# A change to a kernel

A Trainium2 kernel in raw Bass. Each change is traced through the code before it is run; then its result is given, and at the end why.

## The inputs

From the reference program:

~~~python
kernel_name = 'mk_cond_resid_d1_seqx_r4_8c6c49'
_drawn_inputs = setup_inputs
def setup_inputs(seed: int=0):
    np.random.seed(seed)
    _w = jnp.asarray
    def _rec_inputs():
        import jax
        import jax.numpy as jnp
        _rk = jax.random.key(seed)
        x = -0.0002928 + 1 * jax.random.normal(jax.random.fold_in(_rk, 1), (64, 64, 256), jnp.float32)
        _lenS = 64 - jax.random.randint(jax.random.fold_in(_rk, 7), (64,), 0, max(1, 64 // 4) + 1, jnp.int32)
        _lenS2 = 64 - jax.random.randint(jax.random.fold_in(_rk, 8), (64,), 0, max(1, 64 // 4) + 1, jnp.int32)
        cond_256 = -0.106481 + 1.03144 * jax.random.normal(jax.random.fold_in(_rk, 11), (64, 64), jnp.float32)
        return (x, cond_256)
    x, cond_256 = _rec_inputs()
    def _L0_cond_setup():
        import jax, jax.numpy as jnp
        import numpy as np
        TOP_K = 2
        EPS = 1e-06
        B, S, H, G, E, M = (2, 512, 256, 64, 8, 512)
        key = jax.random.key(seed)
        ks = jax.random.split(key, 16)
        s_h = 1.0 / np.sqrt(H)
        s_g = 1.0 / np.sqrt(G)
        s_m = 1.0 / np.sqrt(M)
        return {'x': jax.random.normal(ks[0], (B, S, H), jnp.float32), 'genre_embed': jax.random.normal(ks[1], (B, 1, G), jnp.float32), 'rms_w': jnp.ones((H,), jnp.float32), 'wg_W': jax.random.normal(ks[2], (H, E), jnp.float32) * s_h, 'wg_b': jnp.zeros((E,), jnp.float32), 'gg_W': jax.random.normal(ks[3], (G, E), jnp.float32) * s_g, 'gg_b': jnp.zeros((E,), jnp.float32), 'W1': jax.random.normal(ks[4], (E, H, M), jnp.float32) * s_h, 'b1': jnp.zeros((E, M), jnp.float32), 'W2': jax.random.normal(ks[5], (E, M, M), jnp.float32) * s_m, 'b2': jnp.zeros((E, M), jnp.float32), 'W3': jax.random.normal(ks[6], (E, M, H), jnp.float32) * s_m, 'b3': jnp.zeros((E, H), jnp.float32)}
    _L0_cond_all = _L0_cond_setup()
    _L0_cond_in = {k: v for k, v in _L0_cond_all.items() if k in ('rms_w', 'wg_W', 'wg_b', 'gg_W', 'gg_b', 'W1', 'b1', 'W2', 'b2', 'W3', 'b3')}
    del _L0_cond_all
    return {'x': x, 'cond_256': cond_256, 'L0_cond_rms_w': _L0_cond_in['rms_w'], 'L0_cond_wg_W': _L0_cond_in['wg_W'], 'L0_cond_wg_b': _L0_cond_in['wg_b'], 'L0_cond_gg_W': _L0_cond_in['gg_W'], 'L0_cond_gg_b': _L0_cond_in['gg_b'], 'L0_cond_W1': _L0_cond_in['W1'], 'L0_cond_b1': _L0_cond_in['b1'], 'L0_cond_W2': _L0_cond_in['W2'], 'L0_cond_b2': _L0_cond_in['b2'], 'L0_cond_W3': _L0_cond_in['W3'], 'L0_cond_b3': _L0_cond_in['b3']}
def setup_inputs(seed=0):
    import zlib
    import numpy as np
    out = dict(_drawn_inputs(seed))
    spreads = {'L0_cond_rms_w': (1.0, 0.2),
     'L0_cond_wg_b': (0.0, 0.1),
     'L0_cond_gg_b': (0.0, 0.1),
     'L0_cond_b1': (0.0, 0.32),
     'L0_cond_b2': (0.0, 0.1),
     'L0_cond_b3': (0.0, 0.1)}
    factors = {}
    for name, (base, spread) in spreads.items():
        noise = np.random.default_rng([zlib.crc32(name.encode()), seed]).standard_normal(out[name].shape)
        drawn = base * np.exp(spread * noise) if base else spread * noise
        out[name] = jnp.asarray(drawn.astype(out[name].dtype))
    for name, factor in factors.items():
        out[name] = (out[name] * factor).astype(out[name].dtype)
    return out
~~~

## The kernel

This version passes the check below. Parts that the changes do not touch are left out, as marked.

~~~python
from contextlib import ExitStack
import concourse.bass as bass
from concourse import mybir
ALU = mybir.AluOpType
ACT = mybir.ActivationFunctionType
AX = mybir.AxisListType
RED = bass.bass_isa.ReduceOp
F32 = mybir.dt.float32
F16 = mybir.dt.float16
I32 = mybir.dt.int32
U32 = mybir.dt.uint32
P = 128
E = 8
H = 256
M = 512
N = 4096
J = N // P
G = 64
KH = H // P
KM = M // P
T = 256
SUB = T // P
TILES = (2 * N - E) // T + E
COLS = TILES * SUB
MAXT = N // T
RING = 3
GROUPS = TILES // RING
assert TILES % RING == 0
CHUNK = 2048
CHUNKS = 2 * E
WE = 2 * CHUNK
W1_AT, W3_AT, W2_AT = 0, KH * M, KH * M + KM * H
STAGES = 3
PRM = 12 + H
TOP_LOG = 15
WSCALE = float(2.0 ** 14)
EPS = 1e-6
FAR = 1 << 20
BATCH = 8
HALF = CHUNK // 2
EARLY = 8
FILL = 10
LATE = {i: FILL + i for i in range(CHUNKS - FILL)}
PEELED = 3 * RING
assert EARLY % 2 == 0 and FILL == EARLY + 2 and len(LATE) < PEELED
assert all(2 * e + 1 < FILL or 2 * e + 1 - FILL <= e - 2 for e in range(E))
GUEST = {3: ("hi", 6), 4: ("hi", 5), 5: ("lo", 5), 6: ("lo", 6)}
FIRST_STAGED = STAGES + len(GUEST)
SUMS_AFTER_BATCH = {2: 2, 5: 3}
OUT_AT = (2, 2, 2, 3, 4, 5, 6, 7)
WARM_START = 24
BIAS, MANT = 127, 23
VARIANCES_AT = (1, 2, 3, 4)
XT = 4
Q4 = J // 4
def build_moe(nc, x, small_in, cond_in, weights, b3, out):
    with ExitStack() as ctx:
        def sb(name, shape, dt):
            return ctx.enter_context(nc.sbuf_tensor(name, shape, dt))
        def sem(name):
            return ctx.enter_context(nc.semaphore(name))
        w_hi = sb("w_hi", [P, E * WE], F16)
        w_lo = sb("w_lo", [P, E * WE], F16)
        stage = sb("stage", [P, STAGES, CHUNK], F32)
        prm = sb("prm", [P, E, PRM], F32)
        area = sb("area", [P, J * H], F32)
        ident = sb("ident", [P, P], F32)
        tab_from = sb("tab_from", [P, COLS], I32)
# ... lines 69 to 71 left out
        cfrom = sb("cfrom", [P, RING, SUB], I32)
# ... lines 73 to 87 left out
        ssq = sb("ssq", [P, J], F32)
        var = sb("var", [P, J], F32)[:, :]
        rstd = sb("rstd", [P, J], F32)[:, :]
        wsq = sb("wsq", [P, E, 3], F32)
        fsq = sb("fsq", [P, E, 3], F32)
        ones32 = sb("ones32", [P, P], F32)
        act_bias = sb("act_bias", [P, 2], F32)
        expo = sb("expo", [P, E, 5], I32)
        scale = sb("scale", [P, E, 5], F32)
        inv_scale = sb("inv_scale", [P, E, 5], F32)
        bound = sb("bound", [P, E, 2], F32)
# ... lines 99 to 114 left out
        def take(cols):
            at[0] += cols
            return area[:, at[0] - cols:at[0]]
# ... lines 118 to 124 left out
        x_sb = area[:, :].rearrange("p (j h) -> p j h", j=J)
# ... lines 126 to 144 left out
        hot_r = take(BATCH * T).bitcast(F16).rearrange("p (r n c) -> p r n c", r=2, n=BATCH)
        hot_q = take(3 * BATCH * TILES).bitcast(F16).rearrange("p (r n v c) -> p r n v c", r=2, n=BATCH, v=3)
        assert at[0] <= J * H
        def chunk_scale(q, a):
            which = 2 if q % 2 else a
            return scale[:, q // 2, which:which + 1]
        def unread(first, n):
            return w_lo[:, first:first + n].bitcast(mybir.dt.bfloat16)
        xT = w_hi[:, E * WE - XT * 4 * 2 * P:].bitcast(F32).rearrange("p (r c) -> p r c", r=XT)
        gates_t = w_lo[0:E, 3 * WE:3 * WE + 2 * N].bitcast(F32)
        def staged(q):
            if q in GUEST:
                part, e = GUEST[q]
                return (w_hi if part == "hi" else w_lo)[:, e * WE:(e + 1) * WE].bitcast(F32)
            return stage[:, slot_of(q), :]
        def slot_of(q):
            return q if q < STAGES else (q - FIRST_STAGED) % STAGES
        def turn_of(q):
            return 1 if q < STAGES else 2 + (q - FIRST_STAGED) // STAGES
        def ej(ap):
            return ap.rearrange("p (e j) -> p e j", e=E)
        def je(ap):
            return ap.rearrange("p (e j) -> p j e", e=E)
        def by_half(table):
            return table[:, :].rearrange("p (t u) -> p u t", u=SUB)
# ... lines 170 to 173 left out
        bank = [ctx.enter_context(nc.psum_tensor(f"bank{b}", [P, 512], F32)) for b in range(8)]
        ps_gate, ps_genre = bank[6][:, 0:E * J], bank[7][:, 0:E]
        ps_sums, ps_whole = bank[7][:, 16:19], bank[7][:, 32:48]
# ... lines 177 to 184 left out
        s_w = [sem(f"s_w{c}") for c in range(STAGES)]
        s_out0 = sem("s_out0")
# ... lines 187 to 191 left out
        s_gmm = sem("s_gmm")
        s_gts = sem("s_gts")
        s_gate = sem("s_gate")
        s_ssq = sem("s_ssq")
# ... lines 196 to 198 left out
        s_wsq = sem("s_wsq")
        s_sum = sem("s_sum")
        s_act = sem("s_act")
        s_whole = sem("s_whole")
        s_pool = sem("s_pool")
        s_wsc = sem("s_wsc")
        s_whi = sem("s_whi")
        s_low_p = sem("s_low_p")
        s_low_v = sem("s_low_v")
        s_dve = sem("s_dve")
        s_diff = sem("s_diff")
        s_exp = sem("s_exp")
# ... lines 211 to 218 left out
        s_own = sem("s_own")
        s_idx = sem("s_idx")
        s_prm = sem("s_prm")
# ... lines 222 to 235 left out
        s_y32 = sem("s_y32")
        s_y = sem("s_y")
        s_add = sem("s_add")
        def by_gpsimd(q):
            return q < EARLY
        def lows(q):
            by_pool = 2 * min(q + 1, EARLY)
            return by_pool, 2 * (q + 1) - by_pool
        def wait_staged(engine, q):
            if q in GUEST:
                engine.wait_ge(s_guest[q - STAGES], 16)
            else:
                engine.wait_ge(s_w[slot_of(q)], 16 * turn_of(q))
        def wait_lows(engine, q):
            by_pool, by_dve = lows(q)
            engine.wait_ge(s_low_p, by_pool)
            if by_dve:
                engine.wait_ge(s_low_v, by_dve)
        block = ctx.enter_context(nc.Block())
        @block.sync
        def _(sp):
            for c in range(Q4):
                js = J // Q4
                if c == 1:
                    sp.dma_start(packed[:, :], small_in).then_inc(s_small, 16)
                sp.dma_start(area[:, c * js * H:(c + 1) * js * H],
                             x.rearrange("(p j) h -> p (j h)", p=P)[:, c * js * H:(c + 1) * js * H])\
                  .then_inc(s_x[c], 16)
            for q in range(CHUNKS):
                if q in GUEST:
                    if q == 6:
                        sp.wait_ge(s_ssq, J)
                    sp.dma_start(staged(q), weights[q]).then_inc(s_guest[q - STAGES], 16)
                else:
                    if q >= FIRST_STAGED:
                        wait_lows(sp, q - FIRST_STAGED if q < FIRST_STAGED + STAGES else q - STAGES)
                    sp.dma_start(staged(q), weights[q]).then_inc(s_w[slot_of(q)], 16)
                if q == STAGES - 1:
                    sp.dma_start(prm[:, :, 12:PRM], b3.unsqueeze(0).to_broadcast([P, E, H])).then_inc(s_b3, 16)
                for n, after in enumerate(OUT_AT):
                    if after == q:
                        rows = slice(n * N // len(OUT_AT), (n + 1) * N // len(OUT_AT))
                        sp.dma_start(out[rows, :], x[rows, :]).then_inc(s_out0, 16)
        @block.gpsimd
        def _(pool):
            chain = [0]
            def link(ins):
                chain[0] += 1
                ins.then_inc(s_pool, 1)
                pool.wait_ge(s_pool, chain[0])
# ... lines 286 to 302 left out
            def power_of_two(to, exponent, square):
                link(pool.tensor_scalar(exponent, square.bitcast(I32), -0.5 * 2.0 ** -MANT, 1.5 * BIAS,
                                        ALU.mult, ALU.add))
                return pool.tensor_scalar(to.bitcast(I32), exponent, float(TOP_LOG), 2.0 ** MANT, ALU.add, ALU.mult)
            def inverse(to, exponent):
                return pool.tensor_scalar(to.bitcast(I32), exponent, -2.0 ** MANT,
                                          (2.0 * BIAS - TOP_LOG) * 2.0 ** MANT, ALU.mult, ALU.add)
# ... lines 310 to 315 left out
            def parameters(first, n):
                es = slice(first, first + n)
                one, two = bound[:, es, 0], bound[:, es, 1]
                w1_sq, w2_sq = fsq[:, es, 0], fsq[:, es, 2]
                pool.wait_ge(s_wsc, first + n)
                link(pool.tensor_scalar(one, w1_sq, xmax4, None, ALU.mult))
                link(pool.tensor_tensor(one, one, whole[:, es], ALU.add))
                link(pool.tensor_tensor(two, one, w2_sq, ALU.mult))
                link(pool.tensor_tensor(two, two, whole[:, E + first:E + first + n], ALU.add))
                link(power_of_two(scale[:, es, 3:5], expo[:, es, 3:5], bound[:, es, :]))
                link(inverse(inv_scale[:, es, :], expo[:, es, :]))
                c1, c2, c3 = (prm[:, es, c] for c in range(3))
                s1, s3, s2, sh1, sh2 = (scale[:, es, c] for c in range(5))
                inv_s1, inv_s3, inv_s2, inv_sh1, inv_sh2 = (inv_scale[:, es, c] for c in range(5))
                pool.tensor_scalar(c1, sh1, inv_sx, None, ALU.mult)
                pool.tensor_tensor(c2, sh2, inv_sh1, ALU.mult)
                pool.tensor_tensor(c3, inv_sh2, inv_s3, ALU.mult)
                for at, sh in ((4, sh1), (8, sh2)):
                    bias = prm[:, es, at:at + 4]
                    link(pool.tensor_tensor(bias, bias, sh.unsqueeze(2).to_broadcast([P, n, 4]), ALU.mult))
                pool.tensor_tensor(c1, c1, inv_s1, ALU.mult)
                return pool.tensor_tensor(c2, c2, inv_s2, ALU.mult)
            def low_parts(q):
                for a in range(2):
                    at_w = q * CHUNK + a * HALF
                    pool.wait_ge(s_whi, 2 * q + a + 1)
                    pool.tensor_tensor(w_lo[:, at_w:at_w + HALF], staged(q)[:, a * HALF:(a + 1) * HALF],
                                       w_hi[:, at_w:at_w + HALF], ALU.subtract).then_inc(s_low_p, 1)
            def inverse_rms(c):
                pool.wait_ge(s_var, c + 1)
                js = slice(c * J // 4, (c + 1) * J // 4)
                pool.tensor_tensor(rstd[:, js], var[:, js], halves[:, js], ALU.pow).then_inc(s_pow, 1)
# ... lines 348 to 352 left out
            link(power_of_two(sx, xexpo, xmax_all))
            link(inverse(inv_sx, xexpo))
            pool.memset(prm[:, :, 3:4], 0.0).then_inc(s_sx, 1)
            for q in range(4):
                low_parts(q)
            pool.wait_ge(s_whole, 1)
            parameters(0, 2)
            for q in range(4, EARLY):
                low_parts(q)
            parameters(2, 2)
            def copy_columns(to, table, i, signal):
                pool.tensor_copy(to, table[:, bass.ds(i * SUB, SUB)]).then_inc(signal, 1)
            def gather(i, s, copied):
                pool.wait_ge(s_idx, copied)
                pool.sem_inc(s_own, 1)
                for u in range(SUB):
                    pool.indirect_dma_start(
                        out=xg[:, s, u, :], out_offset=None, in_=x,
                        in_offset=bass.IndirectOffsetOnAxis(ap=cfrom[:, s, u:u + 1].bitcast(U32), axis=0),
                    ).then_inc(s_xg[s], 16)
            def copy_parameters(i, s):
                e = pool.value_load(etile[0:1, bass.ds(i, 1)], min_val=0, max_val=E - 1)
                pool.tensor_copy(cprm[:, s, :], prm[:, :, :].rearrange("p e c -> p (e c)")
                                 [:, bass.ds(e * PRM, PRM)]).then_inc(s_prm, 1)
            def add_rows(i, s):
                for u in range(SUB):
                    pool.indirect_dma_start(
                        out=out, out_offset=bass.IndirectOffsetOnAxis(ap=cto[:, s, u:u + 1].bitcast(U32), axis=0),
                        in_=yb[:, s, u, :], in_offset=None, bounds_check=N - 1, oob_is_err=False,
                        compute_op=ALU.add,
                    ).then_inc(s_add, 16)
            def step(i, s, first=False, late=None, next2=True, next3=True):
                s2 = (s + 2) % RING
                copy_columns(cto[:, s, :], tab_to, i, s_idx)
                if next3:
                    pool.wait_ge(s_xp, i + 1)
                    copy_columns(cfrom[:, s, :], tab_from, i + 3, s_idx)
                    gather(i + 3, s, RING + 2 * i + 2)
                else:
                    last = TILES - RING
                    pool.wait_ge(s_idx, RING + 2 * last + (i - last) + 1)
                if late is not None and late % 2:
                    link(parameters(late // 2, 1))
                if next2:
                    copy_parameters(i + 2, s2)
                pool.wait_ge(s_y, 2 * i + 3)
                pool.sem_inc(s_own, 1)
                if not first:
                    pool.wait_ge(s_add, i * SUB * 16)
                    pool.sem_inc(s_own, 1)
                if next2:
                    copy_columns(cw[:, s2, :], tab_w, i + 2, s_cw)
                add_rows(i, s)
            pool.wait_ge(s_from, 1)
            for i in range(RING):
                copy_columns(cfrom[:, i, :], tab_from, i, s_idx)
                gather(i, i, i + 1)
            pool.wait_ge(s_tab, 1)
            pool.wait_ge(s_b3, 16)
            for i in range(2):
                copy_parameters(i, i)
                copy_columns(cw[:, i, :], tab_w, i, s_cw)
            link(parameters(EARLY // 2, 1))
            pool.wait_ge(s_out0, len(OUT_AT) * 16)
            for i in range(PEELED):
                step(i, i % RING, first=(i == 0), late=LATE.get(i))
            with pool.Fori(PEELED // RING, GROUPS - 1, 1) as g:
                for s in range(RING):
                    step(g * RING + s, s)
# ... lines 422 to 426 left out
        def _(act):
            act.dma_start(cond_g[:, :], cond_in).then_inc(s_small, 16)
            for j in range(J):
                if j % 4 == 0:
                    act.wait_ge(s_x[j // 4], 16)
                act.activation(unread(E * WE - (J - j) * H, H), x_sb[:, j, :], ACT.Square,
                               accum_out=ssq[:, j:j + 1]).then_inc(s_ssq, 1)
            chain = [0]
            def link(ins):
                chain[0] += 1
                ins.then_inc(s_act, 1)
                act.wait_ge(s_act, chain[0])
            def squares(q):
                wait_staged(act, q)
                if q % 2:
                    act.activation(unread(q * CHUNK, CHUNK), staged(q), ACT.Square,
                                   accum_out=wsq[:, q // 2, 2:3]).then_inc(s_wsq, 1)
                else:
                    for a in range(2):
                        act.activation(unread(q * CHUNK + a * HALF, HALF),
                                       staged(q)[:, a * HALF:(a + 1) * HALF], ACT.Square,
                                       accum_out=wsq[:, q // 2, a:a + 1]).then_inc(s_wsq, 1)
            def weight_scales(e):
                act.wait_ge(s_sum, e + 1)
                if e == 0:
                    act.activation(whole, ps_whole, ACT.Copy).then_inc(s_whole, 1)
                act.activation(fsq[:, e, :], ps_sums, ACT.Copy)
                link(act.activation(expo[:, e, 0:3], ps_sums.bitcast(I32), ACT.Identity,
                                    scale=-0.5 * 2.0 ** -MANT, bias=act_bias[:, 0:1]))
                link(act.activation(scale[:, e, 0:3].bitcast(I32), expo[:, e, 0:3], ACT.Identity,
                                    scale=2.0 ** MANT, bias=act_bias[:, 1:2]))
                act.sem_inc(s_wsc, 1)
            def high_parts(q):
                for a in range(2):
                    half = staged(q)[:, a * HALF:(a + 1) * HALF]
                    ins = act.activation(w_hi[:, q * CHUNK + a * HALF:q * CHUNK + (a + 1) * HALF], half, ACT.Copy,
                                         scale=chunk_scale(q, a))
                    if by_gpsimd(q):
                        ins = act.activation(half, half, ACT.Copy, scale=chunk_scale(q, a))
                    ins.then_inc(s_whi, 1)
            act.wait_ge(s_const, 8)
            for q in range(4):
                squares(q)
            for e in range(EARLY // 2):
                weight_scales(e)
                high_parts(2 * e)
                high_parts(2 * e + 1)
                if e == 0:
                    act.wait_ge(s_diff, 1)
                    act.activation(ex, cand_ex, ACT.Exp).then_inc(s_exp, 1)
                if 2 * e + 4 < FILL:
                    squares(2 * e + 4)
                    squares(2 * e + 5)
            weight_scales(EARLY // 2)
            def x_high(i):
                act.wait_ge(s_xp, i + 1)
                act.activation(xt_hi, ps_x[:, :], ACT.Copy, scale=sx).then_inc(s_xhi, 1)
            def activate(i, slot, layer):
                if layer == 0:
                    act.wait_ge(s_prm, i + 1)
                done, signal, to = ((s_l1, s_h1f, h1_32), (s_l2, s_h2f, h2_32))[layer]
                for b in range(2):
                    act.wait_ge(done, 2 * i + b + 1)
                    for a in range(2):
                        m = 2 * b + a
                        act.activation(to[:, m * T:(m + 1) * T], ps_h[layer][b][:, a * T:(a + 1) * T], ACT.Relu,
                                       bias=cprm[:, slot, 4 + 4 * layer + m:5 + 4 * layer + m],
                                       scale=cprm[:, slot, layer:layer + 1]).then_inc(signal, 1)
            def weigh(i, slot):
                act.wait_ge(s_y32, i + 2)
                act.wait_ge(s_cw, i + 1)
                for u in range(SUB):
                    act.activation(yb[:, slot, u, :], y32[:, u * H:(u + 1) * H], ACT.Copy,
                                   scale=cw[:, slot, u:u + 1]).then_inc(s_y, 1)
            def step(i, s, late=None, next1=True, next2=True):
                activate(i, s, 1)
                if next1:
                    activate(i + 1, (s + 1) % RING, 0)
                if next2:
                    x_high(i + 2)
                if late is not None:
                    late_chunk(late)
                weigh(i, s)
            def late_chunk(q):
                if q % 2 == 0:
                    weight_scales(q // 2)
                high_parts(q)
                if q + 2 < CHUNKS:
                    squares(q + 2)
            act.wait_ge(s_tab, 1)
            act.wait_ge(s_sx, 1)
            act.sem_inc(s_y, 1)
            x_high(0)
            high_parts(EARLY)
            squares(EARLY + 2)
            activate(0, 0, 0)
            x_high(1)
            high_parts(EARLY + 1)
            squares(EARLY + 3)
            for i in range(PEELED):
                step(i, i % RING, late=LATE.get(i))
            with act.Fori(PEELED // RING, GROUPS - 1, 1) as g:
                for s in range(RING):
                    step(g * RING + s, s)
# ... lines 531 to 534 left out
        def _(dve):
            chain = [0]
            def link(ins):
                chain[0] += 1
                ins.then_inc(s_dve, 1)
                dve.wait_ge(s_dve, chain[0])
            def low_parts(q):
                for a in range(2):
                    at_w = q * CHUNK + a * HALF
                    dve.wait_ge(s_whi, 2 * q + a + 1)
                    dve.scalar_tensor_tensor(
                        w_lo[:, at_w:at_w + HALF], staged(q)[:, a * HALF:(a + 1) * HALF],
                        chunk_scale(q, a), w_hi[:, at_w:at_w + HALF], ALU.mult, ALU.subtract)\
                        .then_inc(s_low_v, 1)
            dve.memset(ones8, 1.0)
            link(dve.memset(restart[:, :], 1.0))
            link(dve.memset(ej(restart[:, :])[:, :, 0:1], 0.0))
# ... lines 552 to 576 left out
                link(dve.tensor_tensor(rstd, rstd, rms_tmp, ALU.mult))
            def gates_out(jq):
                dve.wait_ge(s_gmm, 2 * jq + 2)
                dve.tensor_copy(gates_t[:, jq * 4 * P:(jq + 1) * 4 * P], bank[4 + jq % 2][0:E, :]).then_inc(s_gts, 1)
            for jq in range(Q4):
                for k in range(KH):
                    u = KH * jq + k
# ... lines 584 to 672 left out
            link(dve.tensor_copy(wsum, inv[:, :, 2, :]))
            link(dve.tensor_tensor(wsum, wsum, inv[:, :, 1, :], ALU.add))
            dve.tensor_scalar(by_half(tab_w), wsum, 1.0 / WSCALE, None, ALU.mult).then_inc(s_tab, 1)
            def x_low(i):
                dve.wait_ge(s_xhi, i + 1)
                dve.scalar_tensor_tensor(xt_lo, ps_x[:, :], sx, xt_hi, ALU.mult, ALU.subtract).then_inc(s_xs, 1)
            def split(i, layer):
                full, half_done, signal = ((s_h1f, s_h1h, s_h1), (s_h2f, s_h2h, s_h2))[layer]
                h, hi, lo = ((h1_32, h1_hi, h1_lo), (h2_32, h2_hi, h2_lo))[layer]
                for b in range(2):
                    cols = slice(b * 2 * T, (b + 1) * 2 * T)
                    dve.wait_ge(full, 4 * i + 2 * b + 2)
                    dve.tensor_copy(hi[:, cols], h[:, cols]).then_inc(half_done, 1)
                    dve.wait_ge(half_done, 2 * i + b + 1)
                    dve.tensor_tensor(lo[:, cols], h[:, cols], hi[:, cols], ALU.subtract).then_inc(signal, 1)
            def finish(i, slot):
                dve.wait_ge(s_l3, i + 1)
                dve.wait_ge(s_y, 2 * i + 1)
                dve.scalar_tensor_tensor(
                    y32.rearrange("p (u h) -> p u h", u=SUB), ps_y[:, :].rearrange("p (u h) -> p u h", u=SUB),
                    cprm[:, slot, 2:3], cprm[:, slot, 12:PRM].unsqueeze(1).to_broadcast([P, SUB, H]),
                    ALU.mult, ALU.add).then_inc(s_y32, 1)
            def step(i, s, late=None, next1=True, next2=True):
                split(i, 1)
                if next1:
                    split(i + 1, 0)
                if next2:
                    x_low(i + 2)
                if late is not None:
                    low_parts(late)
                finish(i, s)
            dve.wait_ge(s_sx, 1)
            dve.sem_inc(s_y32, 1)
            x_low(0)
            low_parts(EARLY)
            split(0, 0)
            x_low(1)
            low_parts(EARLY + 1)
            for i in range(PEELED):
                step(i, i % RING, late=LATE.get(i))
            with dve.Fori(PEELED // RING, GROUPS - 1, 1) as g:
                for s in range(RING):
                    step(g * RING + s, s)
# ... lines 716 to 719 left out
        def _(pe):
            def keep_busy(n, operand):
                for _ in range(n):
                    nc.tensor.matmul(bank[7][:, 0:operand.shape[-1]], operand[:, 0:P], operand, start=True, stop=True)
# ... lines 724 to 733 left out
            def gates(jq):
                if jq >= 2:
                    pe.wait_ge(s_gts, jq - 1)
                for k in range(KH):
                    u = KH * jq + k
                    pe.wait_ge(s_xts, u + 1)
                    nc.tensor.matmul(bank[4 + jq % 2][0:E, :], wgs[:, k, :], xT[:, u % XT, :],
                                     start=(k == 0), stop=(k == KH - 1)).then_inc(s_gmm, 1)
            def gates_back(jq):
                pe.wait_ge(s_gts, jq + 1)
                for j in range(4 * jq, 4 * jq + 4):
                    ins = nc.tensor.transpose(ps_gate[:, j * E:(j + 1) * E], gates_t[:, j * P:(j + 1) * P],
                                              ident[0:E, 0:E])
                return ins
            def weight_sums(e):
                pe.wait_ge(s_wsq, 3 * (e + 1))
                if e == 0:
                    pe.wait_ge(s_norm, 1)
                    nc.tensor.matmul(ps_whole, ones32[:, :], part, start=True, stop=True)
                else:
                    pe.wait_ge(s_wsc, e)
                nc.tensor.matmul(ps_sums, ones32[:, :], wsq[:, e, :], start=True, stop=True).then_inc(s_sum, 1)
            pe.wait_ge(s_const, 1)
            keep_busy(WARM_START, ones16[:, :])
            pe.wait_ge(s_cid, 1)
            transposes(0)
            pe.wait_ge(s_wgs, 1)
            nc.tensor.matmul(ps_genre, cond_s, ggw_s, start=True, stop=True).then_inc(s_genre, 1)
            for jq in range(1, Q4):
                transposes(jq)
                gates(jq - 1)
                if jq >= 2:
                    gates_back(jq - 2)
            weight_sums(0)
            gates(Q4 - 1)
            gates_back(Q4 - 2)
            gates_back(Q4 - 1).then_inc(s_gate, 1)
            pe.wait_ge(s_const, 8)
            pe.wait_ge(s_sel, 1)
            nc.tensor.matmul(ps_behind, behind[:, :], sel16, start=True, stop=True)
            nc.tensor.matmul(ps_total, ones16[:, :], sel16, start=True, stop=True).then_inc(s_cnt, 1)
            weight_sums(1)
            for b in range(2 * J // BATCH):
                pe.wait_ge(s_hot, b + 1)
                for n in range(BATCH):
# ... lines 779 to 786 left out
            def transpose_x(i, slot, turn):
                pe.wait_ge(s_xg[slot], turn * SUB * 16)
                if not (isinstance(i, int) and i == 0):
                    pe.wait_ge(s_xs, i)
                for k in range(KH):
                    for u in range(SUB):
                        ins = nc.tensor.transpose(ps_x[:, k * T + u * P:k * T + (u + 1) * P],
                                                  xg[:, slot, u, k * P:(k + 1) * P], ident[:, :])
                ins.then_inc(s_xp, 1)
            def weights_at(i):
                return pe.value_load(etile[0:1, bass.ds(i, 1)], min_val=0, max_val=E - 1) * WE
# ... lines 798 to 809 left out
            def layer1(i, w):
                if isinstance(i, int):
                    wait_lows(pe, 2 * min(i, E - 1) + 1)
                pe.wait_ge(s_xs, i + 1)
                layer(w, W1_AT, KH, (xt_hi, xt_lo), ps_h[0], s_l1)
            def layer2(i, w):
                pe.wait_ge(s_h1, 2 * i + 2)
                layer(w, W2_AT, KM, (h1_hi, h1_lo), ps_h[1], s_l2)
# ... lines 818 to 826 left out
                                wp[:, bass.ds(w + (W3_AT + k * H), H)],
                                start=(k == 0 and n == 0), stop=(k == KM - 1 and n == 2))
                ins.then_inc(s_l3, 1)
            def step(i, s, turn, next1=True, next2=True):
                w = weights_at(i)
                layer2(i, w)
                if next1:
                    layer1(i + 1, weights_at(i + 1))
                if next2:
                    transpose_x(i + 2, (s + 2) % RING, turn + (s + 2) // RING + 1)
                layer3(i, w)
            weight_sums(4)
            pe.wait_ge(s_tab, 1)
            transpose_x(0, 0, 1)
            layer1(0, weights_at(0))
            transpose_x(1, 1, 1)
            for i in range(PEELED):
                if i in (0, 2, 4):
                    weight_sums(5 + i // 2)
                step(i, i % RING, i // RING)
            wait_lows(pe, CHUNKS - 1)
            with pe.Fori(PEELED // RING, GROUPS - 1, 1) as g:
                for s in range(RING):
# ... lines 850 to 853 left out
def kernel(x, cond_256, L0_cond_rms_w, L0_cond_wg_W, L0_cond_wg_b, L0_cond_gg_W, L0_cond_gg_b,
# ... lines 855 to 880 left out
    args = [nc.dram_tensor(f"in_{name}", a.shape, F32, kind="ExternalInput").ap() for name, a in arrays.items()]
    out = nc.dram_tensor("out", (N, H), F32, kind="ExternalOutput").ap()
# ... lines 883 to 886 left out
~~~

## The check

Each version is built for the chip and then run in the instruction-level simulator with its race detector on. The run must end, and the outputs must be finite and agree with the reference within bounds. A version can fail by a data race, a semaphore race, a deadlock, NaN or inf, wrong values, a read of memory that it has not written, or a refusal by the build. The simulator fills memory that was never written with NaN and refuses most reads of bytes that still belong to an earlier tile.

## Change 1, to the kernel above

~~~diff
--- before.py
+++ after.py
@@ -38,16 +38,23 @@
 FAR = 1 << 20
 BATCH = 8
 HALF = CHUNK // 2
-EARLY = 8
-FILL = 10
-LATE = {i: FILL + i for i in range(CHUNKS - FILL)}
 PEELED = 3 * RING
-assert EARLY % 2 == 0 and FILL == EARLY + 2 and len(LATE) < PEELED
-assert all(2 * e + 1 < FILL or 2 * e + 1 - FILL <= e - 2 for e in range(E))
-GUEST = {3: ("hi", 6), 4: ("hi", 5), 5: ("lo", 5), 6: ("lo", 6)}
-FIRST_STAGED = STAGES + len(GUEST)
-SUMS_AFTER_BATCH = {2: 2, 5: 3}
-OUT_AT = (2, 2, 2, 3, 4, 5, 6, 7)
+EARLY = 5
+SQUARED = 12
+GUEST = {3: ("lo", 2), 4: ("lo", 3), 5: ("lo", 4), 6: ("lo", 5), 7: ("hi", 5), 8: ("lo", 6), 9: ("hi", 6),
+         10: ("lo", 7), 11: ("hi", 7)}
+RINGED = {0: (0, 1, None), 1: (1, 1, None), 2: (2, 1, None), 12: (0, 2, 0), 13: (1, 2, 1), 14: (2, 2, 2),
+          15: (0, 3, 12)}
+BEHIND = {5: 7, 6: 9, 7: 11}
+LOWS_AT = {0: (4, 5), 1: (6, 7), 2: (8, 9), 3: (10, 11, 12), 4: (13,), 5: (14, 15)}
+SQUARES_AT = {0: (12, 13), 1: (14,), 4: (15,)}
+HIGHS_AT = {2: 5, 3: 6, 5: 7}
+SUMS_AT = {2: 6, 5: 7}
+PARAMETERS_AT = {4: 6, 5: 7}
+assert max(LOWS_AT) < PEELED and sorted(GUEST | RINGED) == list(range(CHUNKS))
+assert all(2 * e + 1 in sum((LOWS_AT[i] for i in LOWS_AT if i <= e - 2), ()) for e in range(2, E))
+SUMS_AFTER_BATCH = {3: 4, 7: 5}
+OUT_PARTS = 8
 WARM_START = 24
 BIAS, MANT = 127, 23
 VARIANCES_AT = (1, 2, 3, 4)
@@ -88,10 +95,11 @@
         ssq = sb("ssq", [P, J], F32)
         var = sb("var", [P, J], F32)[:, :]
         rstd = sb("rstd", [P, J], F32)[:, :]
-        wsq = sb("wsq", [P, E, 3], F32)
+        wsq = sb("wsq", [P, E, 4], F32)
         fsq = sb("fsq", [P, E, 3], F32)
         ones32 = sb("ones32", [P, P], F32)
         act_bias = sb("act_bias", [P, 2], F32)
+        unread_late = sb("unread_late", [P, HALF], mybir.dt.bfloat16)
         expo = sb("expo", [P, E, 5], I32)
         scale = sb("scale", [P, E, 5], F32)
         inv_scale = sb("inv_scale", [P, E, 5], F32)
@@ -145,22 +153,18 @@
         hot_r = take(BATCH * T).bitcast(F16).rearrange("p (r n c) -> p r n c", r=2, n=BATCH)
         hot_q = take(3 * BATCH * TILES).bitcast(F16).rearrange("p (r n v c) -> p r n v c", r=2, n=BATCH, v=3)
         assert at[0] <= J * H
+        def unread(first, n):
+            return w_hi[:, first:first + n].bitcast(mybir.dt.bfloat16)
         def chunk_scale(q, a):
             which = 2 if q % 2 else a
             return scale[:, q // 2, which:which + 1]
-        def unread(first, n):
-            return w_lo[:, first:first + n].bitcast(mybir.dt.bfloat16)
         xT = w_hi[:, E * WE - XT * 4 * 2 * P:].bitcast(F32).rearrange("p (r c) -> p r c", r=XT)
-        gates_t = w_lo[0:E, 3 * WE:3 * WE + 2 * N].bitcast(F32)
+        gates_t = w_lo[0:E, 0:WE].bitcast(F32).rearrange("p (r c) -> p r c", r=4)
         def staged(q):
             if q in GUEST:
                 part, e = GUEST[q]
                 return (w_hi if part == "hi" else w_lo)[:, e * WE:(e + 1) * WE].bitcast(F32)
-            return stage[:, slot_of(q), :]
-        def slot_of(q):
-            return q if q < STAGES else (q - FIRST_STAGED) % STAGES
-        def turn_of(q):
-            return 1 if q < STAGES else 2 + (q - FIRST_STAGED) // STAGES
+            return stage[:, RINGED[q][0], :]
         def ej(ap):
             return ap.rearrange("p (e j) -> p e j", e=E)
         def je(ap):
@@ -203,8 +207,7 @@
         s_pool = sem("s_pool")
         s_wsc = sem("s_wsc")
         s_whi = sem("s_whi")
-        s_low_p = sem("s_low_p")
-        s_low_v = sem("s_low_v")
+        s_low = sem("s_low")
         s_dve = sem("s_dve")
         s_diff = sem("s_diff")
         s_exp = sem("s_exp")
@@ -236,21 +239,13 @@
         s_y32 = sem("s_y32")
         s_y = sem("s_y")
         s_add = sem("s_add")
-        def by_gpsimd(q):
-            return q < EARLY
-        def lows(q):
-            by_pool = 2 * min(q + 1, EARLY)
-            return by_pool, 2 * (q + 1) - by_pool
+        def wait_lows(engine, q):
+            engine.wait_ge(s_low, 2 * (q + 1))
         def wait_staged(engine, q):
             if q in GUEST:
                 engine.wait_ge(s_guest[q - STAGES], 16)
             else:
-                engine.wait_ge(s_w[slot_of(q)], 16 * turn_of(q))
-        def wait_lows(engine, q):
-            by_pool, by_dve = lows(q)
-            engine.wait_ge(s_low_p, by_pool)
-            if by_dve:
-                engine.wait_ge(s_low_v, by_dve)
+                engine.wait_ge(s_w[RINGED[q][0]], 16 * RINGED[q][1])
         block = ctx.enter_context(nc.Block())
         @block.sync
         def _(sp):
@@ -263,18 +258,17 @@
                   .then_inc(s_x[c], 16)
             for q in range(CHUNKS):
                 if q in GUEST:
-                    if q == 6:
-                        sp.wait_ge(s_ssq, J)
+                    if q == 11:
+                        sp.wait_ge(s_gmm, KH * Q4)
                     sp.dma_start(staged(q), weights[q]).then_inc(s_guest[q - STAGES], 16)
                 else:
-                    if q >= FIRST_STAGED:
-                        wait_lows(sp, q - FIRST_STAGED if q < FIRST_STAGED + STAGES else q - STAGES)
-                    sp.dma_start(staged(q), weights[q]).then_inc(s_w[slot_of(q)], 16)
-                if q == STAGES - 1:
+                    if RINGED[q][2] is not None:
+                        wait_lows(sp, RINGED[q][2])
+                    sp.dma_start(staged(q), weights[q]).then_inc(s_w[RINGED[q][0]], 16)
+                if q == SQUARED - 1:
                     sp.dma_start(prm[:, :, 12:PRM], b3.unsqueeze(0).to_broadcast([P, E, H])).then_inc(s_b3, 16)
-                for n, after in enumerate(OUT_AT):
-                    if after == q:
-                        rows = slice(n * N // len(OUT_AT), (n + 1) * N // len(OUT_AT))
+                    for n in range(OUT_PARTS):
+                        rows = slice(n * N // OUT_PARTS, (n + 1) * N // OUT_PARTS)
                         sp.dma_start(out[rows, :], x[rows, :]).then_inc(s_out0, 16)
         @block.gpsimd
         def _(pool):
@@ -335,12 +329,6 @@
                     link(pool.tensor_tensor(bias, bias, sh.unsqueeze(2).to_broadcast([P, n, 4]), ALU.mult))
                 pool.tensor_tensor(c1, c1, inv_s1, ALU.mult)
                 return pool.tensor_tensor(c2, c2, inv_s2, ALU.mult)
-            def low_parts(q):
-                for a in range(2):
-                    at_w = q * CHUNK + a * HALF
-                    pool.wait_ge(s_whi, 2 * q + a + 1)
-                    pool.tensor_tensor(w_lo[:, at_w:at_w + HALF], staged(q)[:, a * HALF:(a + 1) * HALF],
-                                       w_hi[:, at_w:at_w + HALF], ALU.subtract).then_inc(s_low_p, 1)
             def inverse_rms(c):
                 pool.wait_ge(s_var, c + 1)
                 js = slice(c * J // 4, (c + 1) * J // 4)
@@ -353,22 +341,15 @@
             link(power_of_two(sx, xexpo, xmax_all))
             link(inverse(inv_sx, xexpo))
             pool.memset(prm[:, :, 3:4], 0.0).then_inc(s_sx, 1)
-            for q in range(4):
-                low_parts(q)
             pool.wait_ge(s_whole, 1)
-            parameters(0, 2)
-            for q in range(4, EARLY):
-                low_parts(q)
-            parameters(2, 2)
+            parameters(0, EARLY + 1)
             def copy_columns(to, table, i, signal):
                 pool.tensor_copy(to, table[:, bass.ds(i * SUB, SUB)]).then_inc(signal, 1)
-            def gather(i, s, copied):
-                pool.wait_ge(s_idx, copied)
-                pool.sem_inc(s_own, 1)
+            def gather(s, rows):
                 for u in range(SUB):
                     pool.indirect_dma_start(
                         out=xg[:, s, u, :], out_offset=None, in_=x,
-                        in_offset=bass.IndirectOffsetOnAxis(ap=cfrom[:, s, u:u + 1].bitcast(U32), axis=0),
+                        in_offset=bass.IndirectOffsetOnAxis(ap=rows[:, u:u + 1].bitcast(U32), axis=0),
                     ).then_inc(s_xg[s], 16)
             def copy_parameters(i, s):
                 e = pool.value_load(etile[0:1, bass.ds(i, 1)], min_val=0, max_val=E - 1)
@@ -387,12 +368,14 @@
                 if next3:
                     pool.wait_ge(s_xp, i + 1)
                     copy_columns(cfrom[:, s, :], tab_from, i + 3, s_idx)
-                    gather(i + 3, s, RING + 2 * i + 2)
+                    pool.wait_ge(s_idx, 2 * i + 2)
+                    pool.sem_inc(s_own, 1)
+                    gather(s, cfrom[:, s, :])
                 else:
                     last = TILES - RING
-                    pool.wait_ge(s_idx, RING + 2 * last + (i - last) + 1)
-                if late is not None and late % 2:
-                    link(parameters(late // 2, 1))
+                    pool.wait_ge(s_idx, 2 * last + (i - last) + 1)
+                if late is not None:
+                    link(parameters(late, 1))
                 if next2:
                     copy_parameters(i + 2, s2)
                 pool.wait_ge(s_y, 2 * i + 3)
@@ -405,17 +388,15 @@
                 add_rows(i, s)
             pool.wait_ge(s_from, 1)
             for i in range(RING):
-                copy_columns(cfrom[:, i, :], tab_from, i, s_idx)
-                gather(i, i, i + 1)
+                gather(i, tab_from[:, i * SUB:(i + 1) * SUB])
             pool.wait_ge(s_tab, 1)
             pool.wait_ge(s_b3, 16)
             for i in range(2):
                 copy_parameters(i, i)
                 copy_columns(cw[:, i, :], tab_w, i, s_cw)
-            link(parameters(EARLY // 2, 1))
-            pool.wait_ge(s_out0, len(OUT_AT) * 16)
+            pool.wait_ge(s_out0, OUT_PARTS * 16)
             for i in range(PEELED):
-                step(i, i % RING, first=(i == 0), late=LATE.get(i))
+                step(i, i % RING, first=(i == 0), late=PARAMETERS_AT.get(i))
             with pool.Fori(PEELED // RING, GROUPS - 1, 1) as g:
                 for s in range(RING):
                     step(g * RING + s, s)
@@ -429,7 +410,7 @@
             for j in range(J):
                 if j % 4 == 0:
                     act.wait_ge(s_x[j // 4], 16)
-                act.activation(unread(E * WE - (J - j) * H, H), x_sb[:, j, :], ACT.Square,
+                act.activation(unread(j * H, H), x_sb[:, j, :], ACT.Square,
                                accum_out=ssq[:, j:j + 1]).then_inc(s_ssq, 1)
             chain = [0]
             def link(ins):
@@ -438,14 +419,18 @@
                 act.wait_ge(s_act, chain[0])
             def squares(q):
                 wait_staged(act, q)
-                if q % 2:
-                    act.activation(unread(q * CHUNK, CHUNK), staged(q), ACT.Square,
-                                   accum_out=wsq[:, q // 2, 2:3]).then_inc(s_wsq, 1)
-                else:
-                    for a in range(2):
-                        act.activation(unread(q * CHUNK + a * HALF, HALF),
-                                       staged(q)[:, a * HALF:(a + 1) * HALF], ACT.Square,
-                                       accum_out=wsq[:, q // 2, a:a + 1]).then_inc(s_wsq, 1)
+                for a in range(2):
+                    n = 2 * q + a
+                    if q < 2 * EARLY:
+                        junk = unread(n * HALF, HALF)
+                    elif q < SQUARED:
+                        act.wait_ge(s_wsq, n - 3)
+                        junk = unread((n - 4) * HALF, HALF)
+                    else:
+                        act.wait_ge(s_wsq, n)
+                        junk = unread_late[:, :]
+                    act.activation(junk, staged(q)[:, a * HALF:(a + 1) * HALF], ACT.Square,
+                                   accum_out=wsq[:, q // 2, 2 * (q % 2) + a:2 * (q % 2) + a + 1]).then_inc(s_wsq, 1)
             def weight_scales(e):
                 act.wait_ge(s_sum, e + 1)
                 if e == 0:
@@ -461,23 +446,24 @@
                     half = staged(q)[:, a * HALF:(a + 1) * HALF]
                     ins = act.activation(w_hi[:, q * CHUNK + a * HALF:q * CHUNK + (a + 1) * HALF], half, ACT.Copy,
                                          scale=chunk_scale(q, a))
-                    if by_gpsimd(q):
-                        ins = act.activation(half, half, ACT.Copy, scale=chunk_scale(q, a))
                     ins.then_inc(s_whi, 1)
             act.wait_ge(s_const, 8)
+            act.wait_ge(s_ssq, J)
             for q in range(4):
                 squares(q)
-            for e in range(EARLY // 2):
+            for e in range(EARLY):
                 weight_scales(e)
+                if e == EARLY - 1:
+                    act.wait_ge(s_wsq, 2 * SQUARED)
                 high_parts(2 * e)
                 high_parts(2 * e + 1)
-                if e == 0:
+                if e == 1:
                     act.wait_ge(s_diff, 1)
                     act.activation(ex, cand_ex, ACT.Exp).then_inc(s_exp, 1)
-                if 2 * e + 4 < FILL:
+                if 2 * e + 4 < SQUARED:
                     squares(2 * e + 4)
                     squares(2 * e + 5)
-            weight_scales(EARLY // 2)
+            weight_scales(EARLY)
             def x_high(i):
                 act.wait_ge(s_xp, i + 1)
                 act.activation(xt_hi, ps_x[:, :], ACT.Copy, scale=sx).then_inc(s_xhi, 1)
@@ -498,33 +484,29 @@
                 for u in range(SUB):
                     act.activation(yb[:, slot, u, :], y32[:, u * H:(u + 1) * H], ACT.Copy,
                                    scale=cw[:, slot, u:u + 1]).then_inc(s_y, 1)
-            def step(i, s, late=None, next1=True, next2=True):
+            def step(i, s, squared=(), late=None, next1=True, next2=True):
                 activate(i, s, 1)
                 if next1:
                     activate(i + 1, (s + 1) % RING, 0)
                 if next2:
                     x_high(i + 2)
+                for q in squared:
+                    squares(q)
                 if late is not None:
-                    late_chunk(late)
+                    if late > EARLY:
+                        weight_scales(late)
+                    wait_lows(act, BEHIND[late])
+                    high_parts(2 * late)
+                    high_parts(2 * late + 1)
                 weigh(i, s)
-            def late_chunk(q):
-                if q % 2 == 0:
-                    weight_scales(q // 2)
-                high_parts(q)
-                if q + 2 < CHUNKS:
-                    squares(q + 2)
             act.wait_ge(s_tab, 1)
             act.wait_ge(s_sx, 1)
             act.sem_inc(s_y, 1)
             x_high(0)
-            high_parts(EARLY)
-            squares(EARLY + 2)
             activate(0, 0, 0)
             x_high(1)
-            high_parts(EARLY + 1)
-            squares(EARLY + 3)
             for i in range(PEELED):
-                step(i, i % RING, late=LATE.get(i))
+                step(i, i % RING, squared=SQUARES_AT.get(i, ()), late=HIGHS_AT.get(i))
             with act.Fori(PEELED // RING, GROUPS - 1, 1) as g:
                 for s in range(RING):
                     step(g * RING + s, s)
@@ -545,7 +527,7 @@
                     dve.scalar_tensor_tensor(
                         w_lo[:, at_w:at_w + HALF], staged(q)[:, a * HALF:(a + 1) * HALF],
                         chunk_scale(q, a), w_hi[:, at_w:at_w + HALF], ALU.mult, ALU.subtract)\
-                        .then_inc(s_low_v, 1)
+                        .then_inc(s_low, 1)
             dve.memset(ones8, 1.0)
             link(dve.memset(restart[:, :], 1.0))
             link(dve.memset(ej(restart[:, :])[:, :, 0:1], 0.0))
@@ -577,7 +559,7 @@
                 link(dve.tensor_tensor(rstd, rstd, rms_tmp, ALU.mult))
             def gates_out(jq):
                 dve.wait_ge(s_gmm, 2 * jq + 2)
-                dve.tensor_copy(gates_t[:, jq * 4 * P:(jq + 1) * 4 * P], bank[4 + jq % 2][0:E, :]).then_inc(s_gts, 1)
+                dve.tensor_copy(gates_t[:, jq % 4, :], bank[4 + jq % 2][0:E, :]).then_inc(s_gts, 1)
             for jq in range(Q4):
                 for k in range(KH):
                     u = KH * jq + k
@@ -673,6 +655,8 @@
             link(dve.tensor_copy(wsum, inv[:, :, 2, :]))
             link(dve.tensor_tensor(wsum, wsum, inv[:, :, 1, :], ALU.add))
             dve.tensor_scalar(by_half(tab_w), wsum, 1.0 / WSCALE, None, ALU.mult).then_inc(s_tab, 1)
+            for q in range(2):
+                low_parts(q)
             def x_low(i):
                 dve.wait_ge(s_xhi, i + 1)
                 dve.scalar_tensor_tensor(xt_lo, ps_x[:, :], sx, xt_hi, ALU.mult, ALU.subtract).then_inc(s_xs, 1)
@@ -692,24 +676,24 @@
                     y32.rearrange("p (u h) -> p u h", u=SUB), ps_y[:, :].rearrange("p (u h) -> p u h", u=SUB),
                     cprm[:, slot, 2:3], cprm[:, slot, 12:PRM].unsqueeze(1).to_broadcast([P, SUB, H]),
                     ALU.mult, ALU.add).then_inc(s_y32, 1)
-            def step(i, s, late=None, next1=True, next2=True):
+            def step(i, s, late=(), next1=True, next2=True):
                 split(i, 1)
                 if next1:
                     split(i + 1, 0)
                 if next2:
                     x_low(i + 2)
-                if late is not None:
-                    low_parts(late)
+                for q in late:
+                    low_parts(q)
                 finish(i, s)
             dve.wait_ge(s_sx, 1)
             dve.sem_inc(s_y32, 1)
             x_low(0)
-            low_parts(EARLY)
+            low_parts(2)
             split(0, 0)
             x_low(1)
-            low_parts(EARLY + 1)
+            low_parts(3)
             for i in range(PEELED):
-                step(i, i % RING, late=LATE.get(i))
+                step(i, i % RING, late=LOWS_AT.get(i, ()))
             with dve.Fori(PEELED // RING, GROUPS - 1, 1) as g:
                 for s in range(RING):
                     step(g * RING + s, s)
@@ -742,17 +726,19 @@
             def gates_back(jq):
                 pe.wait_ge(s_gts, jq + 1)
                 for j in range(4 * jq, 4 * jq + 4):
-                    ins = nc.tensor.transpose(ps_gate[:, j * E:(j + 1) * E], gates_t[:, j * P:(j + 1) * P],
+                    ins = nc.tensor.transpose(ps_gate[:, j * E:(j + 1) * E], gates_t[:, jq % 4, j % 4 * P:(j % 4 + 1) * P],
                                               ident[0:E, 0:E])
                 return ins
             def weight_sums(e):
-                pe.wait_ge(s_wsq, 3 * (e + 1))
+                pe.wait_ge(s_wsq, 4 * (e + 1))
                 if e == 0:
                     pe.wait_ge(s_norm, 1)
                     nc.tensor.matmul(ps_whole, ones32[:, :], part, start=True, stop=True)
                 else:
                     pe.wait_ge(s_wsc, e)
-                nc.tensor.matmul(ps_sums, ones32[:, :], wsq[:, e, :], start=True, stop=True).then_inc(s_sum, 1)
+                nc.tensor.matmul(ps_sums, ones32[:, :], wsq[:, e, 0:3], start=True, stop=False)
+                nc.tensor.matmul(ps_sums[:, 2:3], ones32[:, :], wsq[:, e, 3:4], start=False, stop=True)\
+                  .then_inc(s_sum, 1)
             pe.wait_ge(s_const, 1)
             keep_busy(WARM_START, ones16[:, :])
             pe.wait_ge(s_cid, 1)
@@ -760,19 +746,22 @@
             pe.wait_ge(s_wgs, 1)
             nc.tensor.matmul(ps_genre, cond_s, ggw_s, start=True, stop=True).then_inc(s_genre, 1)
             for jq in range(1, Q4):
+                if jq == Q4 - 1:
+                    weight_sums(0)
                 transposes(jq)
                 gates(jq - 1)
                 if jq >= 2:
                     gates_back(jq - 2)
-            weight_sums(0)
             gates(Q4 - 1)
             gates_back(Q4 - 2)
             gates_back(Q4 - 1).then_inc(s_gate, 1)
+            weight_sums(1)
+            weight_sums(2)
             pe.wait_ge(s_const, 8)
             pe.wait_ge(s_sel, 1)
             nc.tensor.matmul(ps_behind, behind[:, :], sel16, start=True, stop=True)
             nc.tensor.matmul(ps_total, ones16[:, :], sel16, start=True, stop=True).then_inc(s_cnt, 1)
-            weight_sums(1)
+            weight_sums(3)
             for b in range(2 * J // BATCH):
                 pe.wait_ge(s_hot, b + 1)
                 for n in range(BATCH):
@@ -827,23 +816,22 @@
                                 wp[:, bass.ds(w + (W3_AT + k * H), H)],
                                 start=(k == 0 and n == 0), stop=(k == KM - 1 and n == 2))
                 ins.then_inc(s_l3, 1)
-            def step(i, s, turn, next1=True, next2=True):
+            def step(i, s, turn, sums=None, next1=True, next2=True):
                 w = weights_at(i)
                 layer2(i, w)
+                if sums is not None:
+                    weight_sums(sums)
                 if next1:
                     layer1(i + 1, weights_at(i + 1))
                 if next2:
                     transpose_x(i + 2, (s + 2) % RING, turn + (s + 2) // RING + 1)
                 layer3(i, w)
-            weight_sums(4)
             pe.wait_ge(s_tab, 1)
             transpose_x(0, 0, 1)
             layer1(0, weights_at(0))
             transpose_x(1, 1, 1)
             for i in range(PEELED):
-                if i in (0, 2, 4):
-                    weight_sums(5 + i // 2)
-                step(i, i % RING, i // RING)
+                step(i, i % RING, i // RING, sums=SUMS_AT.get(i))
             wait_lows(pe, CHUNKS - 1)
             with pe.Fori(PEELED // RING, GROUPS - 1, 1) as g:
                 for s in range(RING):
~~~

### Trace

1. Hunks in order.
- Constants: EARLY=5, SQUARED=12, GUEST on q 3..11, RINGED on the rest, schedules for lows, squares, highs, sums and parameters.
- Buffers: `wsq` gets 4 columns, `unread_late` is new.
- `unread` moves from `w_lo` to `w_hi`; `gates_t` becomes a ring of 4 in `w_lo` expert 0.
- Semaphores: `s_low_p` and `s_low_v` become `s_low`; `wait_lows` and `wait_staged` follow.
- SP: q=11 waits `s_gmm`; b3 and `out` copies follow q=11.
- Pool: `low_parts` removed; `parameters(0, EARLY + 1)`; first gathers read `tab_from`, without `cfrom` copies and `s_idx` waits; `link(parameters(EARLY // 2, 1))` removed.
- ACT: squares in halves, no rescale of the staged half, highs in steps 2, 3, 5.
- DVE: all lows. PE: `weight_sums` moved, two matmuls each.

2. Do guests collide with junk? WE=4096. x squares write `unread(j*H, H)`, columns 0..8191 of `w_hi`. Weight halves n=0..19 write n*1024, up to column 20479; n=20..23 reuse 16384..20479. Guests in `w_hi` start at expert 5, column 20480. `act.wait_ge(s_ssq, J)` covers the first reuse, `act.wait_ge(s_wsq, n - 3)` the second (n=20 waits 17, so n=16 is done). High parts of expert 4 wait `2 * SQUARED` = 24, all issued by e=3. For n≥24 `unread_late` waits s_wsq≥n. Each of these is a same-engine write order closed by an explicit wait.

3. `xT` occupies `w_hi` columns 28672..32767, which is guest 11. KH*Q4 = 16 is the total of `s_gmm`, so SP loads it after the last gate matmul. `gates_t` slot jq%4: `gates_out(4)` waits s_gmm≥10, incremented by `gates(4)`, which PE issues after `gates_back(0)`. The Trainium skill's TensorE page states that matmuls complete in program order, so slot 0 has been read.

4. Lows in place, on DVE: low 4 writes lo2 first half, over staged(3), last read by low 3 (issued earlier). Low 6 overwrites staged(4) after low 4; low 8 overwrites staged(5); low 10 staged(6); low 12 staged(8); low 14 staged(10). `hi5` holds staged(7), and ACT waits BEHIND[5]=7, s_low≥16, before writing it; experts 6 and 7 wait 9 and 11. Slot 0 turn 3 (q=15) waits low 12, s_low≥26. All match.

5. Can the late schedule hang? ACT step 0 squares 12 and 13, filled after lows 0 and 1. PE step 2 sums 6 needs s_wsq≥28, met. ACT step 3 scales 6 and writes highs 12, 13 behind low 9 from DVE step 2. DVE step 3 then gets low 12. q=15 loads, ACT step 4 squares it, PE step 5 sums 7 at s_wsq≥32, ACT step 5 writes highs 14, 15, DVE step 5 does lows 14, 15. `layer1(7)` needs s_low≥32 in PE step 6. No cycle.

6. Early chain: `weight_sums(2)` needs s_wsq≥12 (squares 4, 5 at e=0) and s_wsc≥2 (start of e=1), both ahead of ACT's `s_diff` wait. Sums 4 and 5 after batches 3 and 7 need s_wsc 4 and 5. Pool's `parameters(0, 6)` waits s_wsc≥6, from `weight_scales(5)` after the last batch; Pool's visible work has nothing the batches need after that point. `weight_sums(0)` now stands before `transposes(7)` and waits `s_norm`; the lines that raise `s_norm` are left out, so this is not decided.

7. Sums: `start=True, stop=False` on columns 16:19, then `start=False` on column 18. The bit of column 18 is set by the first, so the second adds. Both precede `s_sum`. ACT reads after `s_sum`, and the next sums wait `s_wsc`. Closed. Bank 7 still has ps_genre, whose reader is in left-out lines.

8. `s_idx` counts: the prologue no longer increments. Step i copies `cto` then `cfrom`, so after step 0 the value is 2 and the wait is 2*0+2. Last steps: 2*last + (i-last) + 1. Consistent. First gathers read `tab_from` after `pool.wait_ge(s_from, 1)`.

9. What else did the removed `s_idx` wait order? The end of `parameters` is
`pool.tensor_tensor(c1, c1, inv_s1, ALU.mult)`
`return pool.tensor_tensor(c2, c2, inv_s2, ALU.mult)`
with no increment on either; the call `parameters(0, EARLY + 1)` is not wrapped in `link`. c1 and c2 are columns 0 and 1 of `prm`. The next reader of `prm` on Pool is `copy_parameters(0, 0)`, a `tensor_copy` of the whole row of expert e.

10. The Pool instructions between: wait `s_from`, six indirect DMAs, wait `s_tab`, wait `s_b3`, `value_load`, then the copy. `s_from` and `s_tab` come from the routing tables, and the printed producer of `s_tab` reads `wsum`, not `prm`; `s_b3` is a DMA's. The DMAs increment `s_xg`, on which Pool does not wait. None of these follows completion of the c1 and c2 writes.

11. Did anything order it before? Yes: after `parameters(2, 2)`, `copy_columns(cfrom...)` raised `s_idx` on Pool, and `gather` did `pool.wait_ge(s_idx, copied)`; that later Pool instruction's completion stood after the parameter writes. The wait went with the prologue copies. The removed `link(parameters(EARLY // 2, 1))` was a further one, though it came after the first two parameter copies.

12. Does Pool program order suffice? Core k works on its own partitions, and the Trainium skill's GPSIMD page only warns explicitly of a different core's partitions. The kernel, however, closes every dependent Pool pair with `link`, such as `link(pool.tensor_tensor(one, one, whole...))`, though these are same-partition operations; DVE does so with `half_done`, and ACT here with `s_wsq`. The step-time call is `link(parameters(late, 1))`, directly ahead of `copy_parameters`. So a same-engine read after write is treated as needing a semaphore, and the first copies lack one. Expert 0, read by tile 0, is among the experts written.

13. Later parameters: expert 6 at step 4, before tile 6 is copied; expert 7 at step 5, before tile 7; both linked. By then further Pool waits cover the initial writes.

14. Weighing: buffer reuse, counts and the late chain close on printed waits. The `s_norm` position is open but unproven. The unsignalled c1 and c2 writes followed by the read of `prm` in `copy_parameters(0, 0)` occur on every schedule with no ordering wait. The forecast is a data race on `prm` reported by the detector; the remaining doubt is whether it takes Pool's program order as enough.

Verdict before the run: it fails with a data race (chance of passing: 27 in 100).

### Result

The version failed with a data race.

~~~text
RaceCondition: Single-core race (core 0)
READ(prm) without proper synchronization with prior op WRITE(prm) which is Pool instruction #45, but this READ is only synchronized with Pool instructions through #44.
Prior Instruction I-160 :  PL TensorTensor wait:S[s_pool]>=19 out=[dt.float32@prm_set:[[2144, 128], [268, 6]]] in=[dt.float32@prm_set:[[2144, 128], [268, 6]], dt.float32@inv_scale_set:[[40, 128], [5, 6]]] op=AluOpType.mult 
Current Instruction I-192 :  PL TensorCopy out=[dt.float32@cprm_set:[[804, 128], [1, 268]]] in=[dt.float32@prm_set:R[Pool_tmp_197][[2144, 128], [1, 268]]]  update:S[s_prm]++1
~~~

## Trying a fix

Step 9 found it: I-160, Pool #45, is likely the final `c1` write, since it waits `s_pool` >= 19; I-192 is `copy_parameters(0, 0)`, ordered only through #44. The repair needs a counted completion of the last parameter write: `link` at the call.

~~~diff
--- before.py
+++ after.py
@@ -343,5 +343,5 @@
             pool.memset(prm[:, :, 3:4], 0.0).then_inc(s_sx, 1)
             pool.wait_ge(s_whole, 1)
-            parameters(0, EARLY + 1)
+            link(parameters(0, EARLY + 1))
             def copy_columns(to, table, i, signal):
                 pool.tensor_copy(to, table[:, bass.ds(i * SUB, SUB)]).then_inc(signal, 1)
~~~

`link` puts an increment of `s_pool` on the returned `c2` write and waits for it, as the late call does; the earlier `c1` write is covered with it. The chain count moves from 19 to 20 and later links follow it. The new wait depends on Pool's own work alone, so it adds no cycle. The late schedule of squares, highs and lows, not known to have run in full, may still hide a second fault, but its printed counts agree. Chance of passing: 83 in 100.

The patched version passed the check.

The run confirms that the linked call removes the race and that the whole late schedule ends with agreeing values; the patched version was not run on a chip. The patch orders the reported write before the read with a real wait. It gives up only the overlap of Pool's last two parameter multiplies with the instructions behind them. In the patched version, no other printed call drops the instruction that `parameters` returns.

## Why change 1 failed

The deciding rule, that Pool program order alone does not order this write and read, comes from the message. Before the change, `copy_columns(cfrom...)` raised `s_idx` after `parameters(2, 2)`, and the wait on it in `gather` covered the multiplies.

On a chip, both operands start at partition 0 and span 128, so each Q7 core reads only partitions it wrote; the skill page's stale-read case needs a different core. Harm is thus not shown, and likely only the checker objects (not run).

The trace in hindsight. Steps 9 to 11 decided it: the unsignalled final multiplies, the waits in between that do not cover them, and the lost `s_idx` wait.

Step 12 is false where it says the kernel "closes every dependent Pool pair with `link`". The `cfrom` copy to `gather` dependence is closed by `s_idx`, and in the first kernel the same `s_idx` wait, not a link, protected `parameters(2, 2)`, as step 11 states.

Step 6 rested on left-out lines for `s_norm`, and step 7 for the reader of `ps_genre`. The patched version keeps both arrangements, so the simulator accepts them.

To carry over. When a change removes a copy and its wait between two Pool instructions, check which earlier unsignalled Pool writes that wait also covered. Check in particular whether a helper that returns its last instruction for signalling is called without the wrapper.
